# A change to a kernel

A Trainium2 kernel in raw Bass. Each change is traced through the code before it is run; then its result is given, and at the end why.

## The inputs

The reference program's inputs, by name, type and shape:

~~~text
x: float32 [2, 2048, 512]
cond_1024: float32 [2, 512]
L0_cond_Wx: float32 [512, 512]
L0_cond_Wh: float32 [512, 512]
L0_cond_b: float32 [512]
L0_ffn_w1: float32 [2048, 512]
L0_ffn_b1: float32 [2048]
L0_ffn_w2: float32 [512, 2048]
L0_ffn_b2: float32 [512]
~~~

## The kernel

This version passes the check below. Parts that the changes do not touch are left out, as marked.

~~~python
from contextlib import ExitStack
import concourse.bass as bass
from concourse import mybir
ALU = mybir.AluOpType
ACT = mybir.ActivationFunctionType
F32 = mybir.dt.float32
BF16 = mybir.dt.bfloat16
F16 = mybir.dt.float16
U16 = mybir.dt.uint16
I16 = mybir.dt.int16
I32 = mybir.dt.int32
AX_X = mybir.AxisListType.X
AX_XY = mybir.AxisListType.XY
P = 128
BATCH, T, D, F = 2, 2048, 512, 2048
KT = D // P
FT = F // P
COLS = P
CHUNKS = COLS // BATCH
STEPS = T // CHUNKS
SEAM = COLS - BATCH
GUESS = 20
FIXED = 12
# ... lines 24 to 26 left out
WH_SCALE = 256.0
SEAM_TOL = 2.0 ** -17
GTOK = 512
NTOK = BATCH * T
GROUPS = NTOK // GTOK
SLOTS_PER_GROUP = GTOK // COLS
FIRST_GROUP = (STEPS - GUESS) // SLOTS_PER_GROUP
assert FIRST_GROUP * SLOTS_PER_GROUP == STEPS - GUESS == FIXED
X_ORDER = tuple((i + FIRST_GROUP) % GROUPS for i in range(GROUPS))
HALF = GTOK // 2
# ... lines 37 to 40 left out
def guess_of(n):
    step = STEPS - GUESS + (n - GUESS_FROM) // 2
# ... lines 43 to 56 stand in the diff
PAIRS = FT // 2
LAST_TURN = GROUPS - 1
UNCHECKED = 2
ACC_RING = 4
LATE = HELD[0]
SCALED_PAIRS = (GROUPS - 1) * PAIRS + LATE // 2
EPS = 1e-8
ROUND = 1.5 * 2.0 ** 23
ACT_MAX = 255.0
# ... lines 66 to 75 stand in the diff
IDLE_BANK = 7
SPARE_BANK, HIDDEN_BANK = 4, 5
STAT_LINKS = 6
def rnn_ffn_program(nc, xT, h0T, wx, wh, bT, w1, b1T, w2, b2T, ident, yT):
    with ExitStack() as ctx:
        def sb(name, shape, dt):
            return ctx.enter_context(nc.sbuf_tensor(name, shape, dt))
# ... lines 83 to 89 stand in the diff
            return area if dtype == F32 else area.bitcast(dtype)
        xw_words = STEPS * KT * COLS
        xw_area = part(0, xw_words)
        xw = xw_area.rearrange("p (s k c) -> p s k c", s=STEPS, k=KT)
        q_words = GROUPS * KT * GTOK // 2
        q_ints = part(0, q_words, U16).rearrange("p (g k t) -> p g k t", g=GROUPS, k=KT)
# ... lines 96 to 111 left out
        idle_in = part(after_fixed + 3584, GTOK // 2, BF16)
        seam_diff = part(after_fixed + 3584, 512).rearrange("p (k c) -> p k c", k=KT)
        keep_words = FT * GTOK
        keep_at = xw_words + D - keep_words
        assert keep_at + KEPT * keep_words == work + keep_words
# ... lines 117 to 134 stand in the diff
        w2t = sb("w2t", [P, FT, D], F16)
        w1_ints = w2t
        x_done = x_in[:, X_ORDER[2]:X_ORDER[2] + 2]
# ... lines 138 to 143 stand in the diff
            return last_keep[:, last_at(f):last_at(f) + 2, :]
        spill = nc.dram_tensor("spill", (SPILL, P, keep_words), F32, kind="Internal").ap()
# ... lines 146 to 149 left out
        b2_sb = sb("b2_sb", [P, KT], F32)
# ... lines 151 to 154 left out
        w2_scale = sb("w2_scale", [P, KT], F32)
        w2_inv = sb("w2_inv", [P, KT], F32)
# ... lines 157 to 167 left out
        s_hid = sb("s_hid", [P, 1], F32)
        s_hid_inv = sb("s_hid_inv", [P, 1], F32)
        s1 = sb("s1", [P, FT], F32)
        s1_inv = sb("s1_inv", [P, FT], F32)
        s1_bits = sb("s1_bits", [P, FT], F32)
        late_max = sb("late_max", [P, FT - LATE], F32)
        hid_parts = sb("hid_parts", [P, SCALED_PAIRS + FT - LATE], F32)
        bq1 = sb("bq1", [P, FT], F32)
        t1 = sb("t1", [P, FT], F32)
        scale1 = sb("scale1", [P, FT], F32)
        bias1 = sb("bias1", [P, FT], F32)
        s2 = sb("s2", [P, KT], F32)
        s2_inv = sb("s2_inv", [P, KT], F32)
        s2_bits = sb("s2_bits", [P, KT], F32)
        bq2 = sb("bq2", [P, KT], F32)
        t2 = sb("t2", [P, KT], F32)
        bank = ctx.enter_context(nc.psum_tensor("bank", [P, 8, 512], F32))
# ... lines 185 to 199 left out
        w2_turned = sem("w2_turned")
# ... lines 201 to 240 left out
        acc_ready = sem("acc_ready")
        half_ready = sem("half_ready")
        acc_seen = sem("acc_seen")
        acc_kept = sem("acc_kept")
        spare_kept = sem("spare_kept")
        kept_seen = sem("kept_seen")
        spilled = [sem(f"spilled{n}") for n in range(QUARTERS)]
        fetched = [sem(f"fetched{n}") for n in range(QUARTERS)]
        hid_ready = sem("hid_ready")
        hid_turned = sem("hid_turned")
        hid_row = sem("hid_row")
# ... lines 252 to 271 stand in the diff
        def load_flag(engine):
            return engine.value_load(redo_flag[:, :], min_val=0, max_val=P)
        def while_seams_differ(engine, flag, repair, then=lambda: None):
            with engine.If(flag != 0):
                with engine.Fori(1, CHUNKS) as r:
# ... lines 277 to 293 left out
        def xw_part(i, r, t):
            first = X_ORDER[i] * SLOTS_PER_GROUP + t * (SLOTS_PER_GROUP // 2)
# ... lines 296 to 298 left out
        def _(sp):
# ... lines 300 to 335 left out
            for i in range(KT):
                nc.sync.dma_start_transpose(w2t[:, :, i * P:(i + 1) * P],
                                            w2_ints[:, i, :]).then_inc(w2_turned, 16)
            piece = keep_words // QUARTERS
            per = PAIRS // QUARTERS
            for s, g in enumerate(SPILLED):
                for n in range(QUARTERS):
                    sp.wait_ge(acc_kept, ACC_RING + s * PAIRS + (n + 1) * per)
                    if s > 0:
                        sp.wait_ge(spilled[n], 16 * s)
                    at = STORED_AT[g] * keep_words + n * piece
# ... lines 347 to 354 stand in the diff
                        sp.wait_ge(fetched[n], 16 * s)
# ... lines 356 to 381 stand in the diff
            nc.gpsimd.dma_start(b1_sb[:, :], b1T).then_inc(b12_in, 16)
            nc.gpsimd.dma_start(b2_sb[:, :], b2T).then_inc(b12_in, 16)
            nc.gpsimd.memset(ones[:, :], 1.0).then_inc(ones_set, 1)
            nc.gpsimd.memset(ones_col[:, :], 1.0).then_inc(ones_set, 1)
            def x_sums(i):
# ... lines 387 to 394 left out
                nc.gpsimd.tensor_tensor(x_sum(i, 1), x_part(i, 0, 1), x_part(i, 0, 0),
                                        ALU.subtract).then_inc(x_sums_ready, 1)
                pool.wait_ge(x_sums_ready, done + 1)
                nc.gpsimd.tensor_tensor(x_sum(i, 3), x_part(i, 1, 1), x_part(i, 0, 1),
                                        ALU.subtract).then_inc(x_sums_ready, 1)
                nc.gpsimd.tensor_tensor(x_sum(i, 2), x_part(i, 1, 1), x_sum(i, 1),
                                        ALU.subtract).then_inc(x_sums_ready, 1)
                pool.wait_ge(x_sums_ready, done + 3)
                nc.gpsimd.tensor_tensor(x_sum(i, 4), x_part(i, 1, 0), x_sum(i, 2),
# ... lines 404 to 422 stand in the diff
            pe.wait_ge(idle_set, 1)
            idle_products(IDLE_START, 7, idle_in[:, 0:P], idle_in)
            def half_product(n, at, weights, x_half, first=False):
                for k in range(2):
                    for j in range(2):
                        mm = nc.tensor.matmul(bank[:, at, j * HALF:(j + 1) * HALF],
                                              weights[:, k, j * P:(j + 1) * P], x_half[:, k, :],
                                              start=(first and j == 0 and k == 0), stop=(k == 1),
                                              skip_group_check=True)
# ... lines 432 to 587 left out
            for t in range(1, FIXED + 1):
# ... lines 589 to 595 stand in the diff
            keep_going(IDLE_STATES[2])
            count_seams(0, 3)
            def first_pair(states_in, pair, made, by_k=False, last=False):
                tiles = [(f, k) for f in (2 * pair, 2 * pair + 1) for k in range(KT)]
                if by_k:
                    tiles.sort(key=lambda t: t[1])
                for f, k in tiles:
                    if by_k and f == 0:
                        pe.wait_ge(q_ready, k + 1)
                    mm = nc.tensor.matmul(bank[:, f % 8, :], w1t[:, k, f * P:(f + 1) * P],
# ... lines 606 to 642 left out
            pe.wait_ge(acc_kept, all_kept - 1)
            pe.wait_ge(hid_ready, 1)
            nc.tensor.transpose(bank[0:1, HIDDEN_BANK, 0:P], s_hid[:, :], id32[:, :]).then_inc(
# ... lines 646 to 648 left out
            nc.tensor.matmul(bank[:, HIDDEN_BANK, P:P + 1], ones[:, :], stat_row[:, 0:1], start=True,
                             stop=True).then_inc(hid_spread, 1)
# ... lines 651 to 696 stand in the diff
            for k in range(KT):
                nc.scalar.dma_start(x_in[:, X_ORDER[0], k, :], x0_v[k]).then_inc(x0_in[k], 16)
            act.wait_ge(small_in, 32)
            def keep_direct(j):
                act.wait_ge(xw_acc, j + 1)
                first = X_ORDER[0] * SLOTS_PER_GROUP
                nc.scalar.activation(xw[:, first:first + SLOTS_PER_GROUP, j, :],
                                     bank[:, j, :].rearrange("p (s c) -> p s c", c=COLS),
                                     ACT.Identity, bias=b_sb[:, j:j + 1]).then_inc(xw_kept, 1)
# ... lines 706 to 853 left out
            def keep_pair(out, f, first_kept=None):
                for e in range(2):
                    kept = nc.scalar.activation(out[:, e, :], bank[:, (f + e) % 8, :], ACT.Identity,
                                                bias=bq1[:, f + e:f + e + 1],
                                                scale=s1_bits[:, f + e:f + e + 1])
# ... lines 859 to 862 left out
            for turn, g in enumerate(TURNS[:-1]):
# ... lines 864 to 869 left out
                for pair in range(PAIRS):
# ... lines 871 to 873 left out
                    if staged and pair % (PAIRS // QUARTERS) == 0:
                        act.wait_ge(spilled[pair * QUARTERS // PAIRS], (staged[-1] + 1) * 16)
                    f = 2 * pair
                    keep_pair(keep[:, at, f:f + 2, :], f)
            for pair in range(PAIRS):
                f = 2 * pair
                if f not in HELD:
                    act.wait_ge(acc_ready, (GROUPS - 1) * PAIRS + pair + 1)
                    if f > HELD[-1]:
                        act.wait_ge(acc_seen, pair - HELD[0] // 2 + 1)
# ... lines 884 to 922 stand in the diff
                ins.then_inc(link, 1)
                dve.wait_ge(link, value)
            nc.vector.memset(idle_in, 0.0).then_inc(idle_set, 1)
            dve.sem_inc(w_in_free, 2)
            W_LINKS = 6
            def begin_integers(g, scales, inverses, absmax, first, n):
                par = g % 2
                dve.wait_ge(w_landed[par], g * 8 + (16 - 8 * par))
                src = w_in[:, par, :].rearrange("p (a d) -> p a d", a=n)
                cols = slice(first, first + n)
# ... lines 933 to 938 left out
                for a in range(n):
                    last = nc.vector.tensor_scalar(src[:, a, :], src[:, a, :],
# ... lines 941 to 1167 left out
            def chain(ins):
                count[0] += 1
                linked(ins, sc_link, count[0])
            def bias_steps(b, s_inv, t):
                chain(nc.vector.tensor_tensor(t[:, :], b[:, :], s_inv[:, :], ALU.mult))
                chain(nc.vector.tensor_scalar(t[:, :], t[:, :], ROUND, None, ALU.add))
                chain(nc.vector.tensor_scalar(t[:, :], t[:, :], ROUND, None, ALU.subtract))
            def quantised_bias(bq, b, s, t):
                chain(nc.vector.tensor_tensor(t[:, :], t[:, :], s[:, :], ALU.mult))
                chain(nc.vector.tensor_tensor(t[:, :], t[:, :], b[:, :], ALU.subtract))
                chain(nc.vector.tensor_tensor(bq[:, :], b[:, :], t[:, :], ALU.add))
            def early_scales():
# ... lines 1180 to 1185 left out
                dve.sem_inc(sums_scale_ready, 1)
            early_scales()
            def quantise(turn):
                states_of = group_states(TURNS[turn])
                for k in range(KT):
                    out = q_ints[:, Q_SLOT[TURNS[turn]], k, :].rearrange("p (s c) -> p s c", c=COLS)
                    last = nc.vector.tensor_scalar(out, states_of[:, k], s_in_inv[:, :], 0.0,
                                                   ALU.mult, ALU.max)
                last.then_inc(q_ready, 1)
# ... lines 1195 to 1203 stand in the diff
                    source = last_pair(f) if g == LAST else keep[:, STORED_AT[g], f:f + 2, :]
                    nc.vector.tensor_reduce(hid_parts[:, columns:columns + 1], source, AX_XY,
                                            ALU.max).then_inc(kept_seen, 1)
                    columns += 1
            for f, width in ((LATE, 2), (LATE + 2, 2), (LATE + 4, 2), (LATE + 6, 1), (LATE + 7, 1)):
# ... lines 1209 to 1212 left out
                last = nc.vector.tensor_reduce(late_max[:, f - LATE:f - LATE + width],
# ... lines 1214 to 1222 left out
            nc.vector.tensor_reduce(s_hid[:, :], hid_parts[:, :], AX_X, ALU.max).then_inc(hid_ready, 1)
            dve.wait_ge(hid_turned, 1)
            nc.vector.tensor_reduce(stat_row[:, 0:1], bank[0:1, HIDDEN_BANK, 0:P], AX_X,
                                    ALU.max).then_inc(hid_row, 1)
            dve.wait_ge(hid_spread, 1)
# ... lines 1228 to 1293 stand in the diff
    from concourse.bass_utils import run_bass_kernel_spmd
    def steps_first(a):
        a = np.asarray(a).reshape(BATCH, CHUNKS, STEPS, D)
        return np.ascontiguousarray(a.transpose(3, 2, 1, 0).reshape(D, NTOK))
    def by_partition(a, tiles):
# ... lines 1299 to 1320 left out
~~~

## The check

Each version is built for the chip and then run in the instruction-level simulator with its race detector on. The run must end, and the outputs must be finite and agree with the reference within bounds. A version can fail by a data race, a semaphore race, a deadlock, NaN or inf, wrong values, a read of memory that it has not written, or a refusal by the build. The simulator fills memory that was never written with NaN and refuses most reads of bytes that still belong to an earlier tile.

## Change 1, to the kernel above

~~~diff
--- before.py
+++ after.py
@@ -43,14 +43,15 @@
     return step if n >= GUESS_FROM and (n - GUESS_FROM) % 2 == 0 and step < STEPS else None
 KEPT, SPILL = 4, 3
 LAST = 4
-HELD = (8, 9, 10, 11)
-PLACE = {0: 0, 1: 1, 2: 2, 3: 3, 5: 0, 6: 1, 7: 2}
+HELD = (8, 9)
+PLACE = {0: 0, 1: 1, 2: 2, 3: 3, 5: 1, 6: 2, 7: 3}
 SPILLED = (5, 6, 7)
 TURNS = (5, 6, 7, 3, 0, 1, 2, LAST)
 def tokens(g):
     return (g + FIRST_GROUP) % GROUPS
 STORED_AT = {5: 0, 6: 3, 7: 0, 3: 3, 0: 0, 1: 1, 2: 2}
-Q_SLOT = (0, 1, 2, 3, 6, 5, 4, 7)
+Q_SLOT = (0, 1, 2, 3, 7, 5, 4, 6)
+FREE_SLOTS = (Q_SLOT[TURNS[0]], Q_SLOT[TURNS[1]])
 AHEAD = 2
 assert GROUPS == KEPT + SPILL + 1
 QUARTERS = 4
@@ -66,10 +67,13 @@
 W_MIN, W_MAX = -128.0, 127.0
 LOWEST = -1.0e30
 BITS_UNIT = 2.0 ** -24
-HQ_RING = 8
-OWN = (0, 4, 8, 12)
-Y_RING = KT
-TOGETHER = 3
+ORDER = (LAST, 0, 1, 2, 3, 5, 6, 7)
+SIGN_BIT = 32768.0
+Y_SUM, Y_CROSS = 6, 7
+QUARTER = FT // 2 * HALF // 2
+RING_WORDS = 2560
+def y_chain(o):
+    return 4 + o % 2
 IDLE_START = 7
 IDLE_STATES = (5, 2, 1)
 IDLE_HIDDEN = (4, 1, 3)
@@ -83,7 +87,7 @@
         def sem(name):
             return ctx.enter_context(nc.semaphore(name))
         arena_words = (STEPS * KT * COLS + (1 + STEPS) * D + FT * GTOK
-                       + HQ_RING * GTOK // 2 + GTOK)
+                       + RING_WORDS)
         arena = sb("arena", [P, arena_words], F32)
         def part(at, words, dtype=F32):
             area = arena[:, at:at + words]
@@ -117,18 +121,15 @@
         keep_flat = part(keep_at, KEPT * keep_words)
         keep = keep_flat.rearrange("p (g f t) -> p g f t", g=KEPT, f=FT)
         rings = work + keep_words
-        hidden = part(rings, HQ_RING * GTOK // 2, U16).rearrange("p (r t) -> p r t", r=HQ_RING)
-        hq = part(rings, HQ_RING * GTOK // 2, F16).rearrange("p (r t) -> p r t", r=HQ_RING)
         q_first_ints = part(rings, KT * GTOK // 2, U16).rearrange("p (k t) -> p k t", k=KT)
         q_first = part(rings, KT * GTOK // 2, F16).rearrange("p (k t) -> p k t", k=KT)
-        u_own = part(rings + HQ_RING * GTOK // 2, GTOK, I16).rearrange(
-            "p (r t) -> p r t", r=2)
         last_tiles = FT - len(HELD)
         last_keep = part(0, last_tiles * GTOK).rearrange("p (f t) -> p f t", f=last_tiles)
-        xb = part(last_tiles * GTOK, KT * GTOK).rearrange("p (k t) -> p k t", k=KT)
-        y_scaled = part((last_tiles + KT) * GTOK, GTOK)
-        assert (last_tiles + KT + 1) * GTOK <= keep_at
         assert Q_SLOT[LAST] * KT * GTOK // 2 >= last_tiles * GTOK
+        xb_at = 6144
+        xb = part(xb_at, KT * GTOK).rearrange("p (k t) -> p k t", k=KT)
+        spare_at = xb_at + KT * GTOK
+        assert spare_at + 512 <= keep_at
         w1_words = sb("w1_words", [P, KT * F // 2], F32)
         w1t = w1_words[:, :].bitcast(F16).rearrange("p (k f) -> p k f", k=KT)
         wx_sums = w1_words[:, 0:4 * 2 * HALF].rearrange("p (i k n) -> p i k n", i=4, k=2)
@@ -138,6 +139,46 @@
         assert X_ORDER[3] == X_ORDER[2] + 1
         w2_ints = x_done.bitcast(F16).rearrange("p g k t -> p (g k t)").rearrange(
             "p (i f) -> p i f", i=KT)
+        w2_sum1 = part(rings, QUARTER, F16).rearrange("p (k n) -> p k n", k=8)
+        w2_sum2 = part(rings + QUARTER, QUARTER, F16).rearrange("p (k n) -> p k n", k=8)
+        w2_sum4 = [part(at, QUARTER // 2, F16).rearrange("p (k n) -> p k n", k=4)
+                   for at in (rings + 2 * QUARTER, spare_at)]
+        signs = part(FREE_SLOTS[0] * KT * GTOK // 2, QUARTER, U16).rearrange("p (k n) -> p k n", k=8)
+        negated = part(FREE_SLOTS[1] * KT * GTOK // 2, QUARTER, F16).rearrange("p (k n) -> p k n", k=8)
+        def w2_part(c, r):
+            return w2t[:, 8 * c:8 * c + 8, r * HALF:(r + 1) * HALF]
+        def w2_weights(n, k, j):
+            cols = slice(j * P, (j + 1) * P)
+            if n == 3:
+                return w2_sum4[k // 4][:, k % 4, cols]
+            return {1: w2_part(0, 0), 2: w2_part(1, 0), 4: w2_part(1, 1), 5: w2_sum1, 6: w2_sum2,
+                    7: w2_part(0, 1)}[n][:, k, cols]
+        def own_slot(n, words):
+            return w1_words[:, n * QUARTER:n * QUARTER + words]
+        def quarter_area(o, c, t):
+            if o % 2 == 0:
+                slot = {(0, 0): 0, (0, 1): 1, (1, 0): 2, (1, 1): 3} if o == 0 else {
+                    (0, 0): 1, (0, 1): 3, (1, 0): 0, (1, 1): 2}
+                return own_slot(slot[c, t], QUARTER)
+            return part({(0, 0): 3072, (1, 0): 4096, (0, 1): 5120, (1, 1): keep_at + 3072}[c, t],
+                        QUARTER)
+        def quarter(o, c, t, dtype=U16):
+            return quarter_area(o, c, t).bitcast(dtype).rearrange("p (f t) -> p f t", t=HALF)
+        def quarter_sum(o, n):
+            if n == 3:
+                return quarter(o, 0, 1, F16)
+            at = (0 if o % 2 == 0 else keep_at) + (1, 2, 4).index(n) * QUARTER
+            return part(at, QUARTER, F16).rearrange("p (f t) -> p f t", t=HALF)
+        def y_sums(o, r):
+            if o == 0:
+                area = own_slot((0, 2)[r], QUARTER)
+            else:
+                area = part(keep_at + 4096 + (2 * r + 1 - o % 2) * QUARTER, QUARTER)
+            return area.rearrange("p (d t) -> p d t", d=2)
+        def y_part(o, r, t):
+            return y_sums(o, r)[:, :, t * HALF:(t + 1) * HALF]
+        def half_tokens(t):
+            return slice(t * HALF, (t + 1) * HALF)
         def last_at(f):
             return f if f < HELD[0] else f - len(HELD)
         def last_pair(f):
@@ -252,20 +293,32 @@
         hid_spread = sem("hid_spread")
         sums_scale_ready = sem("sums_scale_ready")
         scales1_ready = sem("scales1_ready")
+        w2_summed = sem("w2_summed")
+        w2_masked = sem("w2_masked")
+        w2_encoded = sem("w2_encoded")
+        held_scales = sem("held_scales")
+        s2_link = sem("s2_link")
         scales2_ready = sem("scales2_ready")
-        relu_ready = sem("relu_ready")
-        own_rounded = sem("own_rounded")
-        own_ready = sem("own_ready")
-        hq_used = sem("hq_used")
-        y_acc = sem("y_acc")
-        y_half = sem("y_half")
-        y_ready = sem("y_ready")
-        xb_landed = [sem(f"xb_landed{k}") for k in range(KT)]
-        xb_begun = sem("xb_begun")
-        xb_ready = sem("xb_ready")
-        y_stored = [sem(f"y_stored{k}") for k in range(KT)]
+        b00_half = sem("b00_half")
+        b10_part = sem("b10_part")
+        b_made = {ct: sem(f"b{ct[0]}{ct[1]}_made") for ct in ((0, 0), (0, 1), (1, 0), (1, 1))}
+        t_made = {n: sem(f"t{n}_made") for n in range(1, 5)}
+        y_product = {n: sem(f"y_product{n}") for n in range(1, 8)}
+        y_kept_p1 = sem("y_kept_p1")
+        y_kept_p16 = sem("y_kept_p16")
+        y_kept_p167 = sem("y_kept_p167")
+        y_added_00 = sem("y_added_00")
+        y_added_01 = sem("y_added_01")
+        y_added_11 = sem("y_added_11")
+        y_made_10 = sem("y_made_10")
+        x_back = [sem(f"x_back{r}") for r in range(2)]
+        y_whole = [sem(f"y_whole{r}") for r in range(2)]
+        x_added = sem("x_added")
+        y_stored = [sem(f"y_stored{r}") for r in range(2)]
+        last_stored = sem("last_stored")
         xT_v = xT.rearrange("(k p) (g t) -> g p k t", p=P, t=GTOK)
-        yT_v = yT.rearrange("(k p) (g t) -> g k p t", p=P, t=GTOK)
+        xTr_v = xT.rearrange("(r d p) (g t) -> g r p d t", r=2, p=P, t=GTOK)
+        yTr_v = yT.rearrange("(r d p) (g t) -> g r p d t", r=2, p=P, t=GTOK)
         xTk_v = xT.rearrange("(k p) (g t) -> g k p t", p=P, t=GTOK)
         w1_v = w1.rearrange("(i a p) d -> i p a d", a=4, p=P)
         w2_v = w2.rearrange("(i p) f -> i p f", p=P)
@@ -347,8 +400,8 @@
                     nc.sync.dma_start(spill[s, :, n * piece:(n + 1) * piece],
                                       keep_flat[:, at:at + piece]).then_inc(spilled[n], 16)
             def fetch(s, quarters):
-                sp.wait_ge(relu_ready, (s + 1) * (PAIRS - len(OWN)))
-                sp.wait_ge(own_ready, (s + 1) * len(OWN))
+                for made in b_made.values():
+                    sp.wait_ge(made, s + 3)
                 for n in quarters:
                     sp.wait_ge(spilled[n], 16 * SPILL)
                     if s > 0:
@@ -356,26 +409,44 @@
                     at = PLACE[SPILLED[s]] * keep_words + n * piece
                     nc.sync.dma_start(keep_flat[:, at:at + piece],
                                       spill[s, :, n * piece:(n + 1) * piece]).then_inc(fetched[n], 16)
-            def store(g):
-                for d in range(KT):
-                    sp.wait_ge(y_ready, Y_RING + g * KT + d + 1)
-                    nc.sync.dma_start(yT_v[tokens(g), d], xb[:, d]).then_inc(y_stored[d], 16)
-            def load_again(g):
-                for d in range(KT):
-                    sp.wait_ge(y_stored[d], g * 16)
-                    nc.sync.dma_start(xb[:, d], xTk_v[tokens(g), d]).then_inc(xb_landed[d], 16)
+            def load_again(o, r):
+                if o == 1:
+                    sp.wait_ge(y_stored[r], 16)
+                nc.sync.dma_start(xb[:, 2 * r:2 * r + 2], xTr_v[tokens(ORDER[o]), r]).then_inc(
+                    x_back[r], 16)
+            def store(o, r):
+                sp.wait_ge(y_whole[r], o + 1)
+                source = xb[:, 2 * r:2 * r + 2] if o == 0 else y_sums(o, r)
+                nc.sync.dma_start(yTr_v[tokens(ORDER[o]), r], source).then_inc(y_stored[r], 16)
+            FETCHES = {(0, 0): ((0, (0, 1)),), (1, 1): ((0, (2,)),), (1, 0): ((0, (3,)), (1, (0,))),
+                       (2, 1): ((1, (1,)),), (2, 0): ((1, (2, 3)),), (3, 1): ((2, (0,)),),
+                       (3, 0): ((2, (1,)),), (4, 1): ((2, (2,)),), (4, 0): ((2, (3,)),)}
             sp.wait_ge(acc_ready, GROUPS * PAIRS)
-            for d in range(KT):
-                nc.sync.dma_start(xb[:, d], xTk_v[tokens(0), d]).then_inc(xb_landed[d], 16)
-            for g in range(2 * SPILL):
-                store(g)
-                load_again(g + 1)
-                fetch(g // 2, (0, 1) if g % 2 == 0 else (2, 3))
-            store(GROUPS - 2)
-            load_again(GROUPS - 1)
-            store(GROUPS - 1)
-            for d in range(KT):
-                sp.wait_ge(y_stored[d], 16 * GROUPS)
+            load_again(0, 1)
+            for ct in ((1, 0), (1, 1)):
+                sp.wait_ge(b_made[ct], 1)
+            load_again(0, 0)
+            for o in range(GROUPS - 1):
+                for r in (1, 0):
+                    store(o, r)
+                    load_again(o + 1, r)
+                    for s, quarters in FETCHES.get((o, r), ()):
+                        fetch(s, quarters)
+            o = GROUPS - 1
+            def store_quarter(r, t, source):
+                nc.sync.dma_start(yTr_v[tokens(ORDER[o]), r][:, :, half_tokens(t)], source).then_inc(
+                    last_stored, 16)
+            sp.wait_ge(y_added_11, o + 1)
+            store_quarter(1, 1, y_part(o, 1, 1))
+            sp.wait_ge(y_added_00, o + 1)
+            store_quarter(0, 0, y_part(o, 0, 0))
+            sp.wait_ge(y_made_10, o + 1)
+            store_quarter(1, 0, xb[:, 2:4, half_tokens(0)])
+            sp.wait_ge(y_added_01, o + 1)
+            store_quarter(0, 1, y_part(o, 0, 1))
+            for r in range(2):
+                sp.wait_ge(y_stored[r], 16 * (GROUPS - 1))
+            sp.wait_ge(last_stored, 64)
         @block.gpsimd
         def _(pool):
             nc.gpsimd.dma_start(states[:, 0, :, 0:BATCH], h0T).then_inc(h0_in, 16)
@@ -404,19 +475,67 @@
                                         ALU.subtract).then_inc(x_sums_ready, 1)
             for i in range(1, GROUPS):
                 x_sums(i)
-            pool.wait_ge(scales2_ready, 1)
-            with pool.Fori(0, GROUPS) as g:
-                for d in range(KT):
-                    pool.wait_ge(xb_landed[d], g * 16 + 16)
-                    pool.sem_inc(xb_begun, 1)
-                    nc.gpsimd.tensor_scalar(xb[:, d], xb[:, d], bq2[:, d:d + 1], None,
-                                            ALU.add).then_inc(xb_ready, 1)
+            pool.wait_ge(w2_turned, 16 * KT)
+            pool.wait_ge(acc_ready, PAIRS)
+            nc.gpsimd.tensor_tensor(w2_sum1, w2_part(0, 1), w2_part(1, 1),
+                                    ALU.add).then_inc(w2_summed, 1)
+            pool.wait_ge(w2_summed, 1)
+            nc.gpsimd.tensor_tensor(w2_sum2, w2_sum1, w2_part(0, 0),
+                                    ALU.subtract).then_inc(w2_summed, 1)
+            nc.gpsimd.tensor_tensor(w2_part(0, 1), w2_part(0, 0), w2_part(0, 1),
+                                    ALU.subtract).then_inc(w2_summed, 1)
+            pool.wait_ge(w2_summed, 2)
+            for n in range(2):
+                rows = slice(4 * n, 4 * n + 4)
+                nc.gpsimd.tensor_tensor(w2_sum4[n], w2_part(1, 0)[:, rows], w2_sum2[:, rows],
+                                        ALU.subtract).then_inc(w2_summed, 1)
+            count = [0]
+            def chain(ins):
+                count[0] += 1
+                ins.then_inc(s2_link, 1)
+                pool.wait_ge(s2_link, count[0])
+            pool.wait_ge(scales1_ready, 1)
+            held = slice(HELD[0], HELD[-1] + 1)
+            nc.gpsimd.tensor_scalar(scale1[:, held], s1_bits[:, held], s_hid_inv[:, :], None, ALU.mult)
+            nc.gpsimd.tensor_scalar(bias1[:, held], bq1[:, held], s_hid_inv[:, :], None,
+                                    ALU.mult).then_inc(held_scales, 1)
+            chain(nc.gpsimd.tensor_scalar(s2[:, :], w2_scale[:, :], s_hid[:, :], None, ALU.mult))
+            nc.gpsimd.tensor_scalar(s2_bits[:, :], s2[:, :], 1.0 / BITS_UNIT, None, ALU.mult)
+            chain(nc.gpsimd.tensor_scalar(s2_inv[:, :], w2_inv[:, :], s_hid_inv[:, :], None, ALU.mult))
+            chain(nc.gpsimd.tensor_tensor(t2[:, :], b2_sb[:, :], s2_inv[:, :], ALU.mult))
+            chain(nc.gpsimd.tensor_scalar(t2[:, :], t2[:, :], ROUND, None, ALU.add))
+            chain(nc.gpsimd.tensor_scalar(t2[:, :], t2[:, :], ROUND, None, ALU.subtract))
+            chain(nc.gpsimd.tensor_tensor(t2[:, :], t2[:, :], s2[:, :], ALU.mult))
+            chain(nc.gpsimd.tensor_tensor(t2[:, :], t2[:, :], b2_sb[:, :], ALU.subtract))
+            nc.gpsimd.tensor_tensor(bq2[:, :], b2_sb[:, :], t2[:, :],
+                                    ALU.add).then_inc(scales2_ready, 1)
+            for o in range(GROUPS - 1):
+                for r in (1, 0):
+                    pool.wait_ge(x_back[r], 16 * (o + 1))
+                    if r == 1:
+                        pool.wait_ge(y_added_11, o + 1)
+                        pool.wait_ge(y_made_10, o + 1)
+                    else:
+                        pool.wait_ge(y_added_00, o + 1)
+                        pool.wait_ge(y_added_01, o + 1)
+                    x_of = xb[:, 2 * r:2 * r + 2]
+                    nc.gpsimd.tensor_tensor(x_of if o == 0 else y_sums(o, r), y_sums(o, r), x_of,
+                                            ALU.add).then_inc(y_whole[r], 1)
+            o = GROUPS - 1
+            pool.wait_ge(x_back[0], 16 * GROUPS)
+            pool.wait_ge(x_back[1], 16 * GROUPS)
+            for d in (2, 3):
+                x_of = xb[:, d, half_tokens(0)]
+                last = nc.gpsimd.tensor_scalar(x_of, x_of, bq2[:, d:d + 1], None, ALU.add)
+            last.then_inc(x_added, 1)
+            for kept, r, t in ((y_kept_p1, 0, 0), (y_kept_p16, 0, 1), (y_kept_p167, 1, 1)):
+                pool.wait_ge(kept, 2 * o + 2)
+                nc.gpsimd.tensor_tensor(y_part(o, r, t), y_part(o, r, t),
+                                        xb[:, 2 * r:2 * r + 2, half_tokens(t)],
+                                        ALU.add).then_inc(x_added, 1)
         @block.tensor
         def _(pe):
             pe.sem_inc(acc_kept, ACC_RING)
-            pe.sem_inc(hq_used, HQ_RING)
-            pe.sem_inc(y_ready, Y_RING)
-            pe.sem_inc(y_half, 1)
             def idle_products(n, at, weights, source):
                 for _ in range(n):
                     nc.tensor.matmul(bank[:, at, :], weights, source, start=True, stop=True)
@@ -589,7 +708,7 @@
                 fix_step(t)
             pe.wait_ge(w2_turned, 16 * KT)
             def keep_going(n, at=IDLE_BANK):
-                idle_products(n, at, w1t[:, 0, 0:P], w1t[:, 0, 0:GTOK])
+                idle_products(n, at, w2t[:, 0, 0:P], w2t[:, 0, :])
             pe.wait_ge(fixed_ready, 2 * (FIXED - 1))
             keep_going(IDLE_STATES[0])
             spread_stat(0, lambda: keep_going(IDLE_STATES[1]))
@@ -651,46 +770,88 @@
             keep_going(IDLE_HIDDEN[2], SPARE_BANK)
             pe.wait_ge(acc_kept, all_kept)
             pe.wait_ge(scales1_ready, 1)
-            def second_product(g, f, d):
-                return nc.tensor.matmul(bank[:, 4 + d, :], w2t[:, f, d * P:(d + 1) * P],
-                                        hq[:, f % HQ_RING, :], start=(f == 0), stop=(f == FT - 1))
-            def wait_hidden(g, f):
-                first = f - f % 2
-                mine = sum(o < first for o in OWN)
-                if first in OWN:
-                    pe.wait_ge(own_ready, g * len(OWN) + mine + 1)
-                else:
-                    pe.wait_ge(relu_ready, g * (PAIRS - len(OWN)) + first // 2 - mine + 1)
-            def opening_products(g):
-                for f in range(2):
-                    wait_hidden(g, f)
-                    for d in range(KT - 1):
-                        if f == 0:
-                            pe.wait_ge(y_ready, g * KT + d + 1)
-                        second_product(g, f, d)
-                pe.wait_ge(y_half, g + 1)
-                for f in range(2):
-                    second_product(g, f, KT - 1).then_inc(hq_used, 1)
-            def last_products(g):
-                for d in range(KT):
-                    for f in range(FT - TOGETHER, FT):
-                        if d == 0:
-                            wait_hidden(g, f)
-                        mm = second_product(g, f, d)
-                        if d == KT - 1:
-                            mm.then_inc(hq_used, 1)
-                    if d < KT - 1:
-                        mm.then_inc(y_acc, 1)
-            def second_products(g):
-                opening_products(g)
-                for f in range(2, FT - TOGETHER):
-                    wait_hidden(g, f)
-                    for d in range(KT):
-                        mm = second_product(g, f, d)
-                    mm.then_inc(hq_used, 1)
-                last_products(g)
-            with pe.Fori(0, GROUPS) as g:
-                second_products(g)
+            pe.wait_ge(w2_encoded, 4)
+            pe.wait_ge(w2_summed, 5)
+            def y_half_product(n, at, source, first=False, rows=range(8), wait_at={}):
+                for i, k in enumerate(rows):
+                    if k in wait_at:
+                        pe.wait_ge(wait_at[k], 1)
+                    for j in range(2):
+                        mm = nc.tensor.matmul(bank[:, at, j * HALF:(j + 1) * HALF], w2_weights(n, k, j),
+                                              source[:, k, :], start=(first and i == 0 and j == 0),
+                                              stop=(i == 7), skip_group_check=True)
+                mm.then_inc(y_product[n], 1)
+            def y1(o):
+                if o == 0:
+                    pe.wait_ge(b00_half, 1)
+                    y_half_product(1, y_chain(o), quarter(o, 0, 0, F16), first=True,
+                                   wait_at={4: b_made[0, 0]})
+                    return
+                pe.wait_ge(b_made[0, 0], o + 1)
+                if o >= 2:
+                    pe.wait_ge(y_made_10, o - 1)
+                y_half_product(1, y_chain(o), quarter(o, 0, 0, F16), first=True)
+            def y2(o):
+                if o == 0:
+                    pe.wait_ge(b10_part, 1)
+                    y_half_product(2, Y_SUM, quarter(o, 1, 0, F16), first=True,
+                                   rows=(2, 3, 4, 5, 6, 7, 0, 1), wait_at={0: b_made[1, 0]})
+                    return
+                pe.wait_ge(b_made[1, 0], o + 1)
+                pe.wait_ge(y_added_00, o)
+                y_half_product(2, Y_SUM, quarter(o, 1, 0, F16), first=True)
+            def y6(o):
+                pe.wait_ge(t_made[2], o + 1)
+                pe.wait_ge(y_kept_p1, 2 * o + 2)
+                y_half_product(6, y_chain(o), quarter_sum(o, 2))
+            def y7(o):
+                pe.wait_ge(t_made[3], o + 1)
+                pe.wait_ge(y_kept_p16, 2 * o + 2)
+                y_half_product(7, y_chain(o), quarter_sum(o, 3))
+            def y5(o):
+                pe.wait_ge(t_made[1], o + 1)
+                if o >= 1:
+                    pe.wait_ge(y_added_01, o)
+                y_half_product(5, Y_CROSS, quarter_sum(o, 1), first=True)
+            def y4(o):
+                pe.wait_ge(t_made[4], o + 1)
+                pe.wait_ge(y_kept_p167, 2 * o + 2)
+                y_half_product(4, y_chain(o), quarter_sum(o, 4))
+            def y3(o):
+                pe.wait_ge(b_made[1, 1], o + 1)
+                pe.wait_ge(y_added_11, o + 1)
+                y_half_product(3, Y_CROSS, quarter(o, 1, 1, F16))
+            y1(0)
+            y2(0)
+            y5(0)
+            y6(0)
+            y1(1)
+            y7(0)
+            y2(1)
+            y4(0)
+            y3(0)
+            for o in range(1, GROUPS - 2):
+                y6(o)
+                y1(o + 1)
+                y7(o)
+                y5(o)
+                y4(o)
+                y2(o + 1)
+                y3(o)
+            o = GROUPS - 2
+            y6(o)
+            y1(o + 1)
+            y7(o)
+            y5(o)
+            y4(o)
+            y3(o)
+            o = GROUPS - 1
+            y6(o)
+            y5(o)
+            y7(o)
+            y2(o)
+            y4(o)
+            y3(o)
         @block.scalar
         def _(act):
             x0_v = xTk_v[X_ORDER[0]]
@@ -884,39 +1045,90 @@
                     keep_pair(last_keep[:, last_at(f):last_at(f) + 2, :], f,
                               first_kept=spare_kept if f % 8 == SPARE_BANK and f > HELD[-1] else None)
             act.wait_ge(scales1_ready, 1)
-            def relus(g, source, fetches=None, first=False):
-                for f in range(0, FT, 2):
-                    if f == 4 and not first:
-                        scale_output(g - 1)
-                    if f in OWN:
-                        continue
-                    if fetches is not None:
-                        act.wait_ge(fetched[f * QUARTERS // FT], fetches * 16)
-                    act.wait_ge(hq_used, g * FT + f + 2)
-                    if source is None and f in HELD:
-                        for e in range(2):
-                            made = nc.scalar.activation(
-                                hidden[:, (f + e) % HQ_RING, :], bank[:, (f + e) % 8, :], ACT.Relu,
-                                bias=bias1[:, f + e:f + e + 1], scale=scale1[:, f + e:f + e + 1])
-                    else:
-                        src = last_pair(f) if source is None else source(f)
-                        made = nc.scalar.activation(hidden[:, f % HQ_RING:f % HQ_RING + 2, :], src,
-                                                    ACT.Relu, scale=s_hid_inv[:, 0:1])
-                    made.then_inc(relu_ready, 1)
-            def scale_output(g):
-                d = KT - 1
-                act.wait_ge(hq_used, HQ_RING + g * FT + FT)
-                act.wait_ge(y_ready, Y_RING + g * KT)
-                nc.scalar.mul(y_scaled[:, :], bank[:, 4 + d, :],
-                              s2_bits[:, d:d + 1]).then_inc(y_half, 1)
-            relus(0, lambda f: keep[:, 0, f:f + 2, :], first=True)
+            def relu_quarter(o, c, t):
+                if ORDER[o] in SPILLED:
+                    for n in (2 * c, 2 * c + 1):
+                        act.wait_ge(fetched[n], 16 * (SPILLED.index(ORDER[o]) + 1))
+                nc.scalar.activation(quarter(o, c, t),
+                                     keep[:, PLACE[ORDER[o]], 8 * c:8 * c + 8, half_tokens(t)], ACT.Relu,
+                                     scale=s_hid_inv[:, 0:1]).then_inc(b_made[c, t], 1)
+            def first_uppers():
+                def kept_tiles(t):
+                    at = last_at(HELD[-1] + 1)
+                    return nc.scalar.activation(quarter(0, 1, t)[:, len(HELD):],
+                                                last_keep[:, at:last_tiles, half_tokens(t)], ACT.Relu,
+                                                scale=s_hid_inv[:, 0:1])
+                kept_tiles(0).then_inc(b10_part, 1)
+                act.wait_ge(held_scales, 1)
+                both = w1_words[:, 2 * QUARTER:4 * QUARTER].bitcast(U16).rearrange(
+                    "p (a f t) -> p f a t", a=2, t=HALF)
+                for f in HELD:
+                    held = nc.scalar.activation(both[:, f - FT // 2],
+                                                bank[:, f % 8, :].rearrange("p (a t) -> p a t", a=2),
+                                                ACT.Relu, bias=bias1[:, f:f + 1],
+                                                scale=scale1[:, f:f + 1])
+                held.then_inc(b_made[1, 0], 1)
+                kept_tiles(1).then_inc(b_made[1, 1], 1)
+            def keep_sums(o, r, t, kept):
+                out = y_part(o, r, t)
+                for j in range(2):
+                    d = 2 * r + j
+                    nc.scalar.activation(out[:, j], bank[:, y_chain(o), j * HALF:(j + 1) * HALF],
+                                         ACT.Identity, bias=bq2[:, d:d + 1],
+                                         scale=s2_bits[:, d:d + 1]).then_inc(kept, 1)
+            def sums_free(o, r):
+                if o >= 3:
+                    act.wait_ge(y_stored[r], 16 * (o - 1))
+            def y_keep_p1(o):
+                act.wait_ge(y_product[1], o + 1)
+                if o == 0:
+                    act.wait_ge(t_made[1], 1)
+                sums_free(o, 0)
+                keep_sums(o, 0, 0, y_kept_p1)
+            def y_keep_p16(o):
+                act.wait_ge(y_product[6], o + 1)
+                keep_sums(o, 0, 1, y_kept_p16)
+            def y_keep_p167(o):
+                act.wait_ge(y_product[7], o + 1)
+                if o == 0:
+                    act.wait_ge(t_made[4], 1)
+                sums_free(o, 1)
+                keep_sums(o, 1, 1, y_kept_p167)
+            def lowers(o):
+                if o >= 2:
+                    act.wait_ge(y_product[7], o - 1)
+                relu_quarter(o, 0, 0)
+                if o == 2:
+                    act.wait_ge(y_product[3], 1)
+                relu_quarter(o, 0, 1)
+            def upper(o, t):
+                if o >= 2:
+                    act.wait_ge(y_product[3], o - 1)
+                if o == 2:
+                    act.wait_ge(y_whole[t], 1)
+                relu_quarter(o, 1, t)
+            first_uppers()
             act.wait_ge(scales2_ready, 1)
-            with act.Fori(1, LAST) as g:
-                relus(g, lambda f: keep[:, g, f:f + 2, :])
-            relus(LAST, None)
-            with act.Fori(SPILLED[0], GROUPS) as g:
-                relus(g, lambda f: keep[:, g - SPILLED[0], f:f + 2, :],
-                      fetches=g - (SPILLED[0] - 1))
+            y_keep_p1(0)
+            act.wait_ge(b_made[0, 1], 1)
+            relu_quarter(1, 0, 0)
+            y_keep_p16(0)
+            upper(1, 0)
+            relu_quarter(1, 0, 1)
+            y_keep_p167(0)
+            upper(1, 1)
+            y_keep_p1(1)
+            lowers(2)
+            for o in range(1, GROUPS):
+                y_keep_p16(o)
+                if o + 1 < GROUPS:
+                    upper(o + 1, 1)
+                y_keep_p167(o)
+                if o + 1 < GROUPS:
+                    upper(o + 1, 0)
+                    y_keep_p1(o + 1)
+                if o + 2 < GROUPS:
+                    lowers(o + 2)
         @block.vector
         def _(dve):
             def linked(ins, link, value):
@@ -1195,9 +1407,25 @@
             for turn in range(1, AHEAD):
                 quantise(turn)
             columns = 0
+            def to_bits(n):
+                weights = (w2_sum1, w2_sum2, w2_part(0, 1), w2_part(1, 1))[n]
+                if n > 0:
+                    dve.wait_ge(w2_encoded, n)
+                nc.vector.tensor_scalar(signs, weights, 0.0, SIGN_BIT, ALU.is_lt, ALU.mult)
+                nc.vector.tensor_scalar(negated, weights, -1.0, None,
+                                        ALU.mult).then_inc(w2_masked, 1)
+                dve.wait_ge(w2_masked, 2 * n + 1)
+                nc.vector.tensor_tensor(weights, weights, negated, ALU.max).then_inc(w2_masked, 1)
+                dve.wait_ge(w2_masked, 2 * n + 2)
+                nc.vector.tensor_tensor(weights.bitcast(U16), weights, signs,
+                                        ALU.add).then_inc(w2_encoded, 1)
             for turn, g in enumerate(TURNS):
                 if turn + AHEAD < GROUPS:
                     quantise(turn + AHEAD)
+                if 3 <= turn < 7:
+                    if turn == 3:
+                        dve.wait_ge(w2_summed, 5)
+                    to_bits(turn - 3)
                 for pair in range(LATE // 2 if g == LAST else PAIRS):
                     f = 2 * pair
                     dve.wait_ge(acc_kept, ACC_RING + turn * PAIRS + pair + 1)
@@ -1228,66 +1456,97 @@
             chain(nc.vector.tensor_scalar(s_hid[:, :], bank[:, HIDDEN_BANK, P:P + 1], EPS,
                                           1.0 / ACT_MAX, ALU.max, ALU.mult))
             linked(nc.vector.reciprocal(s_hid_inv[:, :], s_hid[:, :]), scales1_ready, 1)
-            def output(g, tiles, last=False):
-                for d in tiles:
-                    dve.wait_ge(xb_ready, g * KT + d + 1)
-                    if d == KT - 1 and not last:
-                        dve.wait_ge(y_half, 1 + g + 1)
-                        nc.vector.tensor_tensor(xb[:, d], y_scaled[:, :], xb[:, d],
-                                                ALU.add).then_inc(y_ready, 1)
-                        continue
-                    if d < KT - 1:
-                        dve.wait_ge(y_acc, g * (KT - 1) + d + 1)
-                    else:
-                        dve.wait_ge(hq_used, HQ_RING + g * FT + FT)
-                    nc.vector.scalar_tensor_tensor(
-                        out=xb[:, d], in0=bank[:, 4 + d, :], scalar=s2_bits[:, d:d + 1],
-                        in1=xb[:, d], op0=ALU.mult, op1=ALU.add).then_inc(y_ready, 1)
-            def hidden_pair(g, f, source):
-                dve.wait_ge(hq_used, g * FT + f + 2)
-                nc.vector.tensor_scalar(hidden[:, f % HQ_RING:f % HQ_RING + 2, :], source,
-                                        s_hid_inv[:, :], 0.0, ALU.mult,
-                                        ALU.max).then_inc(own_ready, 1)
-            def held_pair(g, f):
-                for e in range(2):
-                    nc.vector.tensor_scalar(u_own[:, e, :], bank[:, (f + e) % 8, :],
-                                            scale1[:, f + e:f + e + 1], bias1[:, f + e:f + e + 1],
-                                            ALU.mult, ALU.add).then_inc(own_rounded, 1)
-                dve.wait_ge(own_rounded, 2)
-                dve.wait_ge(hq_used, g * FT + f + 2)
-                nc.vector.tensor_scalar(hidden[:, f % HQ_RING:f % HQ_RING + 2, :], u_own[:, :, :], 0.0,
-                                        ACT_MAX, ALU.max, ALU.min).then_inc(own_ready, 1)
-            def hidden_group(g, source, fetches=None):
-                for f in OWN:
-                    if f == 4:
-                        output(g - 1, range(KT - 1))
-                    if f == 8:
-                        output(g - 1, range(KT - 1, KT))
-                    if fetches is not None:
-                        dve.wait_ge(fetched[f * QUARTERS // FT], fetches * 16)
-                    if source is None and f in HELD:
-                        held_pair(g, f)
-                    else:
-                        hidden_pair(g, f, last_pair(f) if source is None else source(f))
-            for f in OWN[:2]:
-                hidden_pair(0, f, keep[:, 0, f:f + 2, :])
-            chain(nc.vector.tensor_scalar(s2[:, :], w2_scale[:, :], s_hid[:, :], None, ALU.mult))
-            chain(nc.vector.reciprocal(s2_inv[:, :], s2[:, :]))
-            chain(nc.vector.tensor_scalar(s2_bits[:, :], s2[:, :], 1.0 / BITS_UNIT, None, ALU.mult))
-            bias_steps(b2_sb, s2_inv, t2)
-            quantised_bias(bq2, b2_sb, s2, t2)
-            chain(nc.vector.tensor_scalar(scale1[:, :], s1_bits[:, :], s_hid_inv[:, :], None, ALU.mult))
-            chain(nc.vector.tensor_scalar(bias1[:, :], bq1[:, :], s_hid_inv[:, :], None, ALU.mult))
-            dve.sem_inc(scales2_ready, 1)
-            for f in OWN[2:]:
-                hidden_pair(0, f, keep[:, 0, f:f + 2, :])
-            with dve.Fori(1, LAST) as g:
-                hidden_group(g, lambda f: keep[:, g, f:f + 2, :])
-            hidden_group(LAST, None)
-            with dve.Fori(SPILLED[0], GROUPS) as g:
-                hidden_group(g, lambda f: keep[:, g - SPILLED[0], f:f + 2, :],
-                             fetches=g - (SPILLED[0] - 1))
-            output(GROUPS - 1, range(KT), last=True)
+            def quarter_of_last(t, tiles):
+                return nc.vector.tensor_scalar(quarter(0, 0, t)[:, tiles],
+                                               last_keep[:, tiles, half_tokens(t)], s_hid_inv[:, :],
+                                               0.0, ALU.mult, ALU.max)
+            quarter_of_last(0, slice(0, 4)).then_inc(b00_half, 1)
+            quarter_of_last(0, slice(4, 8)).then_inc(b_made[0, 0], 1)
+            quarter_of_last(1, slice(0, 8)).then_inc(b_made[0, 1], 1)
+            def sum1(o):
+                dve.wait_ge(b00_half, 1)
+                dve.wait_ge(b_made[0, 0], o + 1)
+                dve.wait_ge(b_made[0, 1], o + 1)
+                nc.vector.tensor_tensor(quarter_sum(o, 1), quarter(o, 0, 1), quarter(o, 0, 0),
+                                        ALU.subtract).then_inc(t_made[1], 1)
+            def sum2(o):
+                dve.wait_ge(b_made[1, 1], o + 1)
+                dve.wait_ge(t_made[1], o + 1)
+                nc.vector.tensor_tensor(quarter_sum(o, 2), quarter(o, 1, 1), quarter_sum(o, 1),
+                                        ALU.subtract).then_inc(t_made[2], 1)
+            def sum3(o):
+                dve.wait_ge(b_made[1, 1], o + 1)
+                dve.wait_ge(t_made[1], o + 1)
+                nc.vector.tensor_tensor(quarter_sum(o, 3), quarter(o, 1, 1), quarter(o, 0, 1),
+                                        ALU.subtract).then_inc(t_made[3], 1)
+            def sum4(o):
+                dve.wait_ge(b_made[1, 0], o + 1)
+                dve.wait_ge(t_made[2], o + 1)
+                nc.vector.tensor_tensor(quarter_sum(o, 4), quarter(o, 1, 0), quarter_sum(o, 2),
+                                        ALU.subtract).then_inc(t_made[4], 1)
+            def scaled_onto(o, at, r, out):
+                for j in range(2):
+                    d = 2 * r + j
+                    last = nc.vector.scalar_tensor_tensor(
+                        out=out[:, j], in0=bank[:, at, j * HALF:(j + 1) * HALF],
+                        scalar=s2_bits[:, d:d + 1], in1=out[:, j], op0=ALU.mult, op1=ALU.add)
+                return last
+            def y_add_00(o):
+                dve.wait_ge(y_product[2], o + 1)
+                dve.wait_ge(y_kept_p1, 2 * o + 2)
+                if o == GROUPS - 1:
+                    dve.wait_ge(x_added, 2)
+                scaled_onto(o, Y_SUM, 0, y_part(o, 0, 0)).then_inc(y_added_00, 1)
+            def y_add_11(o):
+                dve.wait_ge(y_product[5], o + 1)
+                dve.wait_ge(y_kept_p167, 2 * o + 2)
+                if o == GROUPS - 1:
+                    dve.wait_ge(x_added, 4)
+                scaled_onto(o, Y_CROSS, 1, y_part(o, 1, 1)).then_inc(y_added_11, 1)
+            def y_add_01(o):
+                dve.wait_ge(y_product[3], o + 1)
+                dve.wait_ge(y_kept_p16, 2 * o + 2)
+                if o == GROUPS - 1:
+                    dve.wait_ge(x_added, 3)
+                scaled_onto(o, Y_CROSS, 0, y_part(o, 0, 1)).then_inc(y_added_01, 1)
+            def y_make_10(o):
+                dve.wait_ge(y_product[4], o + 1)
+                if o == GROUPS - 1:
+                    dve.wait_ge(x_added, 1)
+                    last = scaled_onto(o, y_chain(o), 1, xb[:, 2:4, half_tokens(0)])
+                else:
+                    out = y_part(o, 1, 0)
+                    for j in range(2):
+                        last = nc.vector.tensor_scalar(
+                            out[:, j], bank[:, y_chain(o), j * HALF:(j + 1) * HALF],
+                            s2_bits[:, 2 + j:3 + j], bq2[:, 2 + j:3 + j], ALU.mult, ALU.add)
+                last.then_inc(y_made_10, 1)
+            sum1(0)
+            sum2(0)
+            y_add_00(0)
+            sum3(0)
+            sum4(0)
+            sum1(1)
+            y_add_11(0)
+            sum2(1)
+            y_make_10(0)
+            sum3(1)
+            for o in range(1, GROUPS - 1):
+                y_add_01(o - 1)
+                y_add_00(o)
+                sum4(o)
+                sum1(o + 1)
+                y_add_11(o)
+                sum2(o + 1)
+                y_make_10(o)
+                sum3(o + 1)
+            o = GROUPS - 1
+            y_add_01(o - 1)
+            sum4(o)
+            y_add_11(o)
+            y_add_00(o)
+            y_make_10(o)
+            y_add_01(o)
 def kernel(**inputs):
     import numpy as np
     import concourse.bacc as bacc
~~~

### Trace

1. The diff, in order.
- HELD becomes (8, 9). PLACE, Q_SLOT and FREE_SLOTS change. The hq, hidden and u_own rings go, and RING_WORDS = 2560.
- xb stays at word 6144. New views: w2 sums, signs, negated, quarter areas, quarter sums, y_sums. Banks: Y_SUM 6, Y_CROSS 7, chain 4 or 5.
- Semaphores b_made, t_made, y_product, y_kept, y_added, x_back, y_whole and y_stored replace the old ones.
- SP: new load, store and fetch order. Pool: weight sums, scale chain, residual adds. PE: seven products per group. ACT: relu quarters and keeps. DVE: to_bits, B sums, output adds.

2. Space. CHUNKS = 64, STEPS = 32, so xw_words = 16384, keep_words = 8192 and keep_at = 8704. Keep ends at 41472 = rings. Old tail: 8*256+512 = 2560 words, the same as RING_WORDS. QUARTER = 1024, so w2_sum1, w2_sum2 and w2_sum4[0] fill 1024+1024+512 = 2560. The other w2_sum4 half is 8192..8704, ending at keep_at. Nothing grows.

3. Does xb (6144..8192) damage last_keep (0..7168)? `load_again(0, 1)` writes 7168..8192, the slot of q group 4, after `acc_ready >= GROUPS * PAIRS`. `load_again(0, 0)` writes 6144..7168, tiles 12 and 13 of last_keep, after b_made[1,0] and b_made[1,1]. Their readers are first_uppers, so this closes.

4. signs is 5120..6144 (group 5) and negated 4096..5120 (group 6). to_bits begins at turn 3, after DVE has waited for turns 0 to 2. ACT later writes last_keep slots 8 to 11 there only for f >= 10, behind acc_seen. q_first shares w2_sum1; Pool waits `acc_ready, PAIRS`. The lines using q_first are left out.

5. Algebra. S1 = W01+W11, S2 = S1-W00, S3 = W00-W01, S4 = W10-S2. T1 = B01-B00, T2 = B11-T1, T3 = B11-B01, T4 = B10-T2. Chain: P1, +P6, +P7, +P4. Cross: P5, +P3. Outputs: (0,0) = P1+P2, (0,1) = P1+P6+P5+P3, (1,1) = P1+P6+P7+P5, (1,0) = P1+P6+P7+P4, which is Winograd's form. Products 4 to 7 use encoded weights and real sums; 1, 2 and 3 use real weights and encoded activations. Each has one BITS_UNIT factor, matching s2_bits. Sums stay under 1024 in magnitude, exact in fp16.

6. PSUM flags. Only i = 0, j = 0 of a first product has start. By the Trainium skill's PSUM page it clears the bits of the whole bank, so the j = 1 half then overwrites. Products 6, 7, 4 and 3 add. y6 waits y_kept_p1, y7 waits p16, y4 waits p167 and y3 waits y_added_11, so no reader meets a write. y1(o) waits `y_made_10, o - 1`, which frees its chain bank. Held banks 0 and 1 are apart from 4 to 7.

7. Area reuse. o = 0 uses w1 slots 0 to 3. y_sums(0) takes slot 0 after t_made[1] and product 1, and slot 2 after t_made[4] and product 7, which follows y2(0). o = 2 takes slot 1 after product 7, slot 3 after product 3, and slots 2 and 0 after y_whole. For o = 1 the b11 area is keep slot 0, tiles 6 and 7, already read by the lower relus; y_sums there begins after both uppers. sum1(3) overwrites sum1(1): DVE has passed y_add_01(1), after y3(1), hence after y5(1). This closes.

8. Fetch. Group 5 goes to slot 1, last read at o = 2; `made, s + 3` is 3. Groups 6 and 7 need 4 and 5. At (0, 0) SP waits for upper(2), which needs y_whole = 1 from Pool, whose x loads were already issued. Group 7's last quarter is requested at (4, 0), before upper(7, 0) in ACT's trip o = 6. No cycle appears.

9. Pool: `scale1` has no increment of its own; held_scales sits on the next Pool instruction. Each core does its share of the first before the second, and completion needs all eight cores. Closed. All Pool operands are SBUF.

10. y_stored. Which increments can meet ACT's wait? `act.wait_ge(y_stored[r], 16 * (o - 1))` for o >= 3 must mean that stores 0 to o-2 landed. At o = 3, r = 0 the value is 32: stores 0 and 1. SP's `store` waits only `y_whole[r], o + 1` and increments y_stored by 16. `load_again` waits y_stored only for o = 1, so store 0 is complete, while SP waits on no y_stored count for store 1 before store 2.

11. Can store(2, 0) be issued while ACT still waits for 32? It needs y_whole[0] = 3, hence y_added_00(2) and y_added_01(2), hence y_product[3] = 3. PE issues y3(2) after y2(3), which needs b_made[1,0] = 4. ACT makes that in upper(3, 0), just before `y_keep_p1(3)`, which holds the wait. y3(2) needs nothing from y_keep_p1(3). DVE's y_add_01(2) follows y_make_10(2) and sum3(3), also free of it. Pool's x_back = 48 shows that load 2 landed.

12. So store 2 may already be in flight on y_stored[0] when ACT reaches its wait for 32. The DMA page of the Trainium skill warns that two DMAs in flight on one semaphore can fill each other's count, and that completion is not FIFO. y_sums(3, 0) is the source of store(1, 0), so a false pass would also let ACT overwrite bytes being stored. r = 1 has the same shape in y_keep_p167(3).

13. Do the other DMA semaphores share it? spilled and fetched are serialised by `wait_ge(spilled[n], 16 * s)` and `wait_ge(fetched[n], 16 * s)`. Loads on x_back[r] are separated by y_whole. last_stored is awaited only at its total. This leaves y_stored, on which SP waits between stores only for o = 1. Store 1 normally lands long before store 2 is issued.

14. Weighing: algebra, banks, areas and progress close. The one open doubt is ACT's wait on y_stored, which increments of a later store might meet. It concerns the ordering itself, and any data overlap comes second. A semaphore race is forecast, with real doubt over how strictly stores from one queue are judged.

Verdict before the run: it fails with a semaphore race (chance of passing: 45 in 100).

### Result

The version failed with a data race.

~~~text
RaceCondition: Single-core race (core 0)
READ(arena) without proper synchronization with prior op WRITE(arena) which is Activation instruction #414, but this READ is only synchronized with Activation instructions through #413.
Prior Instruction I-4429 : ACT Activation wait:S[acc_seen]>=4 out=[dt.float32@arena_set+6144:[[44032, 128], [1, 512]]] in=[dt.float32@bank_set+3072:[[4096, 128], [1, 512]], dt.float32@bq1_set+14:[[16, 128], [1, 1]], dt.float32@s1_bits_set+14:[[16, 128], [1, 1]], 0] func=ActivationFunctionType.Identity 
Current Instruction I-4432 : ACT Activation wait:S[scales1_ready]>=1 out=[dt.uint16@w1_words_set+4608:[[8192, 128], [1, 1536]]] in=[dt.float32@arena_set+4096:[[44032, 128], [512, 6], [1, 256]], 0, dt.float32@s_hid_inv_set:[[1, 128], [1, 1]], 0] func=ActivationFunctionType.Relu  update:S[b10_part]++1
~~~

## Trying a fix

The message's prior write is ACT #414: bank 6 (word 3072), bias column 14, arena word 6144, so it keeps f = 14 in tile 12 of `last_keep`. The reader is `kept_tiles(0)`, six tiles from word 4096, updating `b10_part`. Its `scales1_ready` wait covers ACT only through #413, the keep of f = 13. PE waits `all_kept - 1` before the hidden-maximum exchange and `all_kept` only afterwards, so DVE's scale does not carry the last pair. The new `first_uppers` reads directly behind that scale. It needs its own wait on `acc_kept`: 4 initial counts, 64 pairs, less one held pair, 67. That count likely equals left-out `all_kept`. Separately, step 12 doubted ACT's wait on `y_stored`; here SP also awaits earlier stores before issuing another.

~~~diff
--- before.py
+++ after.py
@@ -417,4 +417,6 @@
             def store(o, r):
                 sp.wait_ge(y_whole[r], o + 1)
+                if o > 0:
+                    sp.wait_ge(y_stored[r], 16 * o)
                 source = xb[:, 2 * r:2 * r + 2] if o == 0 else y_sums(o, r)
                 nc.sync.dma_start(yTr_v[tokens(ORDER[o]), r], source).then_inc(y_stored[r], 16)
@@ -1059,4 +1061,5 @@
                                                 last_keep[:, at:last_tiles, half_tokens(t)], ACT.Relu,
                                                 scale=s_hid_inv[:, 0:1])
+                act.wait_ge(acc_kept, ACC_RING + GROUPS * PAIRS - len(HELD) // 2)
                 kept_tiles(0).then_inc(b10_part, 1)
                 act.wait_ge(held_scales, 1)
~~~

At 67 every keep, #414 included, has completed before `kept_tiles(0)` reads. The keeps depend on nothing in `first_uppers`, so the wait adds no cycle; its risk is the count, since the increments in `keep_pair` are left out. On SP, store o now follows completion of stores 0 to o-1, so its increments follow those ACT counts. An earlier store needs no later work. Another fault among the new areas could still be hidden. Chance of passing: 68 in 100.

The patched version failed with a data race.

~~~text
RaceCondition: Single-core race (core 0)
WRITE(arena) without proper synchronization with prior op READ(arena) which is Activation instruction #426, but this WRITE is only synchronized with Activation instructions through #424.
Prior Instruction I-4461 : ACT Activation out=[dt.uint16@arena_set+10240:[[88064, 128], [1, 2048]]] in=[dt.float32@arena_set+8960:[[44032, 128], [512, 8], [1, 256]], 0, dt.float32@s_hid_inv_set:[[1, 128], [1, 1]], 0] func=ActivationFunctionType.Relu  update:S[b01_made]++1
Current Instruction I-4466 : ACT Activation out=[dt.uint16@arena_set+23552:[[88064, 128], [1, 2048]]] in=[dt.float32@arena_set+13056:[[44032, 128], [512, 8], [1, 256]], 0, dt.float32@s_hid_inv_set:[[1, 128], [1, 1]], 0] func=ActivationFunctionType.Relu  update:S[b11_made]++1
~~~

### A second try, on top of the first

The first fault is gone: the run passes `b10_part` and reaches a hidden race, also of ACT against itself. Prior #426 is `relu_quarter(1, 0, 1)`, updating `b01_made`; it reads tiles 0 to 7 of keep slot 0 from word 8960. The current instruction is `upper(1, 1)`, writing 1024 words from uint16 23552, word 11776 = `keep_at + 3072`: tiles 6 and 7 of that slot. Between them `y_keep_p167(0)` waits for product 7, which follows `y_kept_p16` and so carries ACT only through #424. Step 7 called these tiles already read, but issue order is not completion. The area chosen in `quarter_area` needs `b_made[0, 1]` at 2. Put before `upper(1, 1)`, it also covers `upper(1, 0)`, whose reads `y_keep_p1(1)` overwrites. Later ACT reuses have waits through PE or the stores.

~~~diff
--- before.py
+++ after.py
@@ -1108,4 +1108,6 @@
                 if o >= 2:
                     act.wait_ge(y_product[3], o - 1)
+                if o == 1 and t == 1:
+                    act.wait_ge(b_made[0, 1], 2)
                 if o == 2:
                     act.wait_ge(y_whole[t], 1)
~~~

The counts are one from DVE for group o = 0 and one from #426, so 2 means that both lower quarters of o = 1 have been read. #426 is issued earlier and needs nothing from `upper(1, 1)`, so no cycle arises, and the next increment, in `lowers(2)`, comes after the wait. `y_keep_p1(1)` then writes only halves already read. The remaining risk is another reuse in later groups that neither run has reached. Chance of passing: 77 in 100.

The patched version passed the check.

The passing run confirms both ACT waits together, and so the count 67, which rested on left-out increments in `keep_pair`; the patched version was not run on a chip. The patch cures both reported races and keeps the seven products. No message named the SP wait on `y_stored` and no run tested it alone: it is redundant at o = 1, where `load_again` already waits. The printed code shows no other place to mend.

## Why change 1 failed

Both messages rest on one rule: program order on ACT does not order its read after its own earlier write, nor its write after its own earlier read. A completion that it has observed must cover the earlier access. The rule comes from the messages.

Before the change, `relus(LAST, None)` read `last_keep` only after earlier groups. Its `hq_used` waits then needed PE products issued after `pe.wait_ge(acc_kept, all_kept)`, so every keep was covered. ACT wrote its outputs to the `hidden` ring and `y_scaled`, never over the keep slots it read, so the second pair did not exist.

Chip harm is unclear. The Trainium skill's VectorE page reports stale same-engine reads on trn2 and says an intervening DVE op removes them. For ScalarE it gives only an accumulator output used as `scale`. Neither pair was run on a chip.

The trace in hindsight. Step 3 named `first_uppers` as a reader of `last_keep` but checked only the later xb overwrite, not whether the tiles had landed. Setting `last_keep[:, at:last_tiles, half_tokens(t)]` beside `pe.wait_ge(acc_kept, all_kept - 1)` would have shown the missing pair.

Step 7 relied on ACT program order. "Already read by the lower relus" hid the second race, and "begins after both uppers" left `y_keep_p1(1)` without a wait that covers the reads of `upper(1, 0)`; the second try's wait covers both. The step also passed over the writes of `upper(1, 0)` and `relu_quarter(1, 0, 1)` at words 4096 to 6144, which the `kept_tiles` calls read. Those are covered by a borrowed chain: `y_keep_p16(0)` waits for product 6, which waits for `t_made[2]`, and `sum2(0)` waits for `b_made[1, 1]`.

Step 14 therefore closed the areas too early and forecast a different fault from the one reported. Of the ordering doubt in steps 10 to 12 only this holds: store 2's increments were not ordered after ACT's wait. The patched version makes SP wait for store 1 before store 2. Neither failing run reported a race on `y_stored`. The first ran without the SP wait but stopped at an earlier race.

To carry over. When a change makes ACT read an area that ACT itself wrote earlier, or overwrite one that it wrote or read, find a semaphore wait or an explicit drain that covers the last of those accesses, and count which increment the borrowed chain really waits for, such as `all_kept - 1`.
